# A change to a kernel

A Trainium2 kernel in Tile. Each change is traced through the code before it is run; then its result is given, and at the end why.

## The inputs

From the reference program:

~~~python
kernel_name = 'mk_decoder_postln_d2_seqx_r4_038e91'
~~~

The reference program's inputs, by name, type and shape:

~~~text
x: float32 [32, 256, 256]
ctx_1024: float32 [32, 77, 256]
mask_BxS2_ik0: int32 [32, 77]
L0_attn_Wq: float32 [256, 256]
L0_attn_bq: float32 [256]
L0_attn_Wk: float32 [256, 256]
L0_attn_bk: float32 [256]
L0_attn_Wv: float32 [256, 256]
L0_attn_bv: float32 [256]
L0_attn_Wo: float32 [256, 256]
L0_attn_bo: float32 [256]
L0_xattn_w_q: float32 [256, 256]
L0_xattn_w_kv: float32 [256, 512]
L0_xattn_w_proj: float32 [256, 256]
L0_xattn_b_proj: float32 [256]
L0_xattn_g_x: float32 [256]
L0_xattn_b_x: float32 [256]
L0_xattn_g_kv: float32 [256]
L0_xattn_b_kv: float32 [256]
L0_ffn_attn_mask: bool [1024, 1024]
L0_ffn_Wg: float32 [256, 16]
L0_ffn_Wq: float32 [16, 256, 64]
L0_ffn_bq: float32 [16, 64]
L0_ffn_Wkv: float32 [16, 256, 128]
L0_ffn_bkv: float32 [16, 128]
L0_ffn_Wo: float32 [16, 64, 256]
L0_ffn_bo: float32 [256]
L0_ffn_ln_g: float32 [256]
L0_ffn_ln_b: float32 [256]
L1_attn_g: float32 [256]
L1_attn_W_in: float32 [1024, 256]
L1_attn_W_out: float32 [256, 512]
L1_attn_conv_w: float32 [512, 4]
L1_attn_conv_b: float32 [512]
L1_attn_W_x: float32 [33, 512]
L1_attn_W_dt: float32 [512, 1]
L1_attn_b_dt: float32 [512]
L1_attn_A_log: float32 [512, 16]
L1_attn_D: float32 [512]
L1_xattn_Wq: float32 [256, 256]
L1_xattn_bq: float32 [256]
L1_xattn_Wk: float32 [256, 256]
L1_xattn_bk: float32 [256]
L1_xattn_Wv: float32 [256, 256]
L1_xattn_bv: float32 [256]
L1_xattn_Wo: float32 [256, 256]
L1_xattn_bo: float32 [256]
L1_ffn_w_gate: float32 [1024, 256]
L1_ffn_w_up: float32 [1024, 256]
L1_ffn_w_down: float32 [256, 1024]
~~~

## The kernel

This version passes the check below. Parts that the changes do not touch are left out, as marked.

~~~python
from contextlib import ExitStack
import concourse.bass as bass
import concourse.tile as tile
from concourse import mybir
from concourse.masks import make_identity
F32 = mybir.dt.float32
BF16 = mybir.dt.bfloat16
I32 = mybir.dt.int32
U32 = mybir.dt.uint32
AF = mybir.ActivationFunctionType
ALU = mybir.AluOpType
AX = mybir.AxisListType
PSUM = bass.MemoryType.PSUM
DRAM = bass.MemoryType.DRAM
P = 128
S = 32
T = 256
D = 256
NK = 77
NR = S * NK
H = 16
NCT = (NR + P - 1) // P
EPS = 1e-5
class Ctx:
    def __init__(self, tc, cpool):
        self.tc = tc
        self.nc = nc = tc.nc
        self.ident = cpool.tile([P, P], F32, name="ident")
        make_identity(nc, self.ident)
        self.nhalf = cpool.tile([P, 64], F32, name="nhalf")
        nc.gpsimd.memset(self.nhalf, -0.5)
        self.hmask = self.block_mask(cpool, 16, "hmask")
    def block_mask(self, pool, size, name):
        nc = self.nc
        n = P // size
        m = pool.tile([P, n], F32, name=name)
        nc.gpsimd.memset(m, 1.0)
        nc.gpsimd.affine_select(
            out=m, in_=m, compare_op=ALU.is_ge, fill=0.0, base=0, pattern=[[-size, n]], channel_multiplier=1
        )
        nc.gpsimd.affine_select(
            out=m, in_=m, compare_op=ALU.is_ge, fill=0.0, base=size - 1, pattern=[[size, n]], channel_multiplier=-1
        )
        return m
    def bc(self, ap, n):
        return ap.unsqueeze(2).to_broadcast([ap.shape[0], ap.shape[1], n])
    def rows(self, pool, src, n, name):
        t = pool.tile([P, n], src.dtype, name=name)
        self.nc.sync.dma_start(t, src.partition_broadcast(P))
        return t
    def col(self, pool, src, name):
        k = src.shape[0] // P
        t = pool.tile([P, k], F32, name=name)
        self.nc.sync.dma_start(t, src.rearrange("(k p) -> p k", p=P))
        return t
    def weight(self, pool, src, name, rows=P):
        k = src.shape[0] // rows
        t = pool.tile([rows, k, src.shape[1]], F32, name=name)
        self.nc.sync.dma_start(t, src.rearrange("(k p) n -> p k n", p=rows))
        return t
    def rsqrt(self, out, v, eps):
        nc = self.nc
        nc.gpsimd.tensor_scalar(out, v, 1.0, eps, op0=ALU.mult, op1=ALU.add)
        nc.gpsimd.tensor_tensor(out, out, self.nhalf[: out.shape[0], : out.shape[1]], op=ALU.pow)
    def moments(self, pool, y, k, rows=P):
        nc = self.nc
        st = pool.tile([P, k, 6], F32, name="st", bufs=3)
        mv = pool.tile([P, k, 2], F32, name="mv", bufs=3)
        for i in range(k):
            nc.vector.bn_stats(st[:rows, i, :], y[:rows, i, :])
            nc.vector.bn_aggr(mv[:rows, i, :], st[:rows, i, :])
        return mv
    def transposes(self, ps, src, k):
        for i in range(k):
            for j in range(D // P):
                self.nc.tensor.transpose(ps[:, j, i * P : (i + 1) * P], src[:, i, j * P : (j + 1) * P], self.ident)
def pipeline(gens, period):
    gens = iter(gens)
    live, rounds, more = [], 0, True
    while more or live:
        if more and rounds % period == 0:
            g = next(gens, None)
            if g is None:
                more = False
            else:
                live.append(g)
        live = [g for g in live if next(g, live) is not live]
        rounds += 1
def mm(nc, out, pairs):
    n = len(pairs)
    for i, (lhsT, rhs) in enumerate(pairs):
        nc.tensor.matmul(out, lhsT, rhs, start=(i == 0), stop=(i == n - 1))
CHUNKS = [min(P, 8 * NK - P * c) for c in range(5)]
HV = 17
def vblock_pieces():
    out = []
    for h in range(8):
        r, k = h * NK, 0
        while k < NK:
            c, p = divmod(r + k, P)
            n = min(NK - k, P - p)
            out.append((h, k, n, c, p))
            k += n
    return out
class Attention:
    def __init__(self, cx, pool, ps_sc, ps_mm, ngroup, nbuf, npr, npt):
        self.cx = cx
        self.pool = pool
        self.ps_sc, self.ps_mm = ps_sc, ps_mm
# ... lines 110 to 116 left out
        for i in range(nbuf):
            t = pool.tile([P, 2, 5, 8, HV], F32, name=f"vblk{i}", bufs=1)
# ... lines 119 to 122 left out
            t = pool.tile([P, 2, 8, NK], F32, name=f"kblk{i}", bufs=1)
            nc.gpsimd.memset(t, 0.0)
            self.kblks.append(t)
    def ones(self, t, p, n):
        nc = self.cx.nc
        tmp = self.pool.tile([P, 2], F32, name="vones", bufs=2)
# ... lines 129 to 138 left out
    def load(self, b, kd, vd):
        nc = self.cx.nc
        kb, vb = self.kblks[b % self.nbuf], self.vblks[b % self.nbuf]
        for h in range(8):
            sl = slice(16 * h, 16 * h + 16)
            nc.sync.dma_start(kb[sl, :, h, :], kd[sl, :, b * NK : (b + 1) * NK])
        for h, k, n, c, p in vblock_pieces():
            nc.sync.dma_start(
                vb[p : p + n, :, c, h, :16],
                vd[b * NK + k : b * NK + k + n, :].rearrange("k (f e d) -> k f e d", f=2, e=8)[:, :, h, :],
            )
        return kb, vb
    def scores(self, qT, kb, f, t, fill):
        cx, pool = self.cx, self.pool
        nc = cx.nc
        pr = pool.tile([P, 8, NK], F32, name="pr", bufs=self.npr)
        mx = pool.tile([P, 8], F32, name="mx", bufs=4)
        n = self.ngroup
        for g0 in range(0, 2, n):
            sc = self.ps_sc.tile([P, n, 512], F32, name="sc")
# ... lines 159 to 173 left out
        self.act(pr, pr, AF.Exp, scale=0.25)
        return pr.rearrange("p h k -> p (h k)")
    def turn(self, pr):
        nc, ident = self.cx.nc, self.cx.ident
        pT = self.pool.tile([P, 5, P], F32, name="pT", bufs=self.npt)
        tp = self.ps_mm.tile([P, 4, P], F32, name="mm")
        for c in range(4):
            nc.tensor.transpose(tp[:, c, :], pr[:, c * P : (c + 1) * P], ident)
        self.act(pT[:, 0:4, :], tp, AF.Copy)
        tq = self.ps_mm.tile([P, P], F32, name="mm")
        nc.tensor.transpose(tq[: CHUNKS[4], :], pr[:, 4 * P :], ident)
        nc.vector.tensor_copy(pT[: CHUNKS[4], 4, :], tq[: CHUNKS[4], :])
        return pT
    def attend(self, vb, pTs):
        nc = self.cx.nc
        ps = self.ps_mm.tile([P, 2, 8, HV], F32, name="mm")
# ... lines 190 to 195 left out
        sm = self.pool.tile([P, 2, 8], F32, name="sm", bufs=4)
        nc.vector.reciprocal(sm, ps[:, :, :, 16])
        o = self.pool.tile([P, 2, 8, 16], F32, name="o", bufs=1)
        nc.vector.tensor_tensor(o, ps[:, :, :, :16], sm.unsqueeze(3).to_broadcast([P, 2, 8, 16]), op=ALU.mult)
        return o.rearrange("p f h d -> p f (h d)")
    def run(self, qT, kb, vb, oT, fill=None):
# ... lines 202 to 204 left out
        for n in range(len(tiles) + self.lag):
# ... lines 206 to 209 left out
            if n >= self.lag:
# ... lines 211 to 213 left out
                if f == 1:
# ... lines 215 to 217 left out
                    ps = self.ps_mm.tile([P, 2, P], F32, name="mm")
# ... lines 219 to 222 left out
def scaled_rows(cx, pool, w, g):
    for k in range(w.shape[1]):
        cx.nc.vector.tensor_scalar(w[:, k, :], w[:, k, :], g[:, k : k + 1], None, op0=ALU.mult)
def col_bias(cx, pool, ps_mm, w, b, n, name):
    nc = cx.nc
    ps = ps_mm.tile([P, n // P], F32, name="mm")
    for m in range(n // P):
        mm(nc, ps[:, m : m + 1], [(w[:, k, m * P : (m + 1) * P], b[:, k : k + 1]) for k in range(w.shape[1])])
    t = pool.tile([P, n // P], F32, name=name)
    nc.vector.tensor_copy(t, ps)
    return t
def row_bias(cx, pool, ps_mm, w, b, name):
    nc = cx.nc
    n = w.shape[2]
    ps = ps_mm.tile([P, n], F32, name="mm")
    lhs = pool.tile([P, w.shape[1], P], F32, name=name + "l")
    nc.vector.tensor_copy(lhs, cx.bc(b, P))
    mm(nc, ps, [(lhs[:, k, :], w[:, k, :]) for k in range(w.shape[1])])
    t = pool.tile([P, n], F32, name=name)
    nc.vector.tensor_copy(t, ps)
    return t
def context_rows(cx, pool, src):
    nc = cx.nc
    ct = pool.tile([P, NCT, D], F32, name="ctrows")
    full = NR // P
    for i in range(0, full, 5):
        j = min(full, i + 5)
        nc.sync.dma_start(ct[:, i:j, :], src[i * P : j * P, :].rearrange("(i p) d -> p i d", p=P))
    nc.sync.dma_start(ct[: NR - full * P, full, :], src[full * P :, :])
    return ct
def context_transposed(cx, pool, ps_mm, ct, ctT):
    nc = cx.nc
    for i in range(NCT):
        n = min(P, NR - i * P)
        ps = ps_mm.tile([P, 2, P], F32, name="mm")
        for j in range(2):
            nc.tensor.transpose(ps[:, j, :n], ct[:n, i, j * P : (j + 1) * P], cx.ident[:n, :n])
        nc.scalar.activation(ctT[:, :, i * P : i * P + n], ps[:, :, :n], AF.Copy)
def context_values(cx, pool, ps_mm, ctT, wv, bias, vd):
    nc = cx.nc
    for i in range(NCT):
        n = min(P, NR - i * P)
        ps = ps_mm.tile([P, D], F32, name="mm")
        mm(nc, ps[:n, :], [(ctT[:, k, i * P : i * P + n], wv[:, k, :]) for k in range(2)])
        vt = pool.tile([P, D], F32, name="vt", bufs=2)
        nc.vector.tensor_tensor(vt[:n, :], ps[:n, :], bias[:n, :], op=ALU.add)
        nc.sync.dma_start(vd[i * P : i * P + n, :], vt[:n, :])
def stage12(cx, w, x, ctx2, mask, x2d, stop_at=2):
    tc, nc = cx.tc, cx.nc
    with ExitStack() as es:
        wp = es.enter_context(tc.tile_pool(name="w12", bufs=1))
        dp = es.enter_context(tc.tile_pool(name="d12", bufs=1, space=DRAM))
        ps_sc = es.enter_context(tc.tile_pool(name="ps_sc", bufs=2, space=PSUM))
        ps_mm = es.enter_context(tc.tile_pool(name="ps_mm", bufs=4, space=PSUM))
# ... lines 277 to 280 left out
        bkv = wp.tile([P, 2, D], F32, name="bkv")
# ... lines 282 to 297 left out
        kd = dp.tile([P, 2, NR], F32, name="kd12")
        m0 = wp.tile([P, NR], BF16, name="m0")
        vd = dp.tile([NR, D], F32, name="vd")
        fillc = wp.tile([P, P], BF16, name="fillc")
# ... lines 302 to 304 left out
        with tc.tile_pool(name="prep12", bufs=1) as pp:
            m1 = pp.tile([P, NR], BF16, name="m1")
            for i in range(0, NR, NR // 8):
                mi = pp.tile([P, NR // 8], I32, name="mi", bufs=2)
# ... lines 309 to 312 left out
            ctT = pp.tile([P, 2, NR], F32, name="ctT")
            full = NR // P
            mvs = pp.tile([P, NCT, 2], F32, name="mvs")
            st = pp.tile([P, NCT, 6], F32, name="stc")
# ... lines 317 to 321 left out
            rs = pp.tile([P, NCT], F32, name="rsc")
# ... lines 323 to 329 left out
            for c0 in range(0, NR, 512):
                c1 = min(NR, c0 + 512)
                kt = pp.tile([P, 2, 512], F32, name="kt", bufs=2)
                for m in range(2):
                    ps = ps_mm.tile([P, 512], F32, name="mm")
# ... lines 335 to 340 left out
        sp = es.enter_context(tc.tile_pool(name="s12", bufs=2))
        at = Attention(cx, sp, ps_sc, ps_mm, 2, 4, 4, 4)
        def batch(b):
            xin = sp.tile([P, 2, D], F32, name="xin", bufs=3)
            nc.sync.dma_start(xin, x[b].rearrange("(t p) d -> p t d", p=P))
            ps = ps_mm.tile([P, 2, T], F32, name="mm")
            cx.transposes(ps, xin, 2)
            xT = sp.tile([P, 2, T], F32, name="xT", bufs=3)
            nc.scalar.activation(xT, ps, AF.Copy)
            yield
            ps = ps_mm.tile([P, 2, T], F32, name="mm")
            for m in range(2):
                mm(nc, ps[:, m, :], [(wq[:, k, m * P : (m + 1) * P], xT[:, k, :]) for k in range(2)])
            qe = sp.tile([P, 2, T], F32, name="qe")
            qr = sp.tile([P, 2, T], F32, name="qr")
# ... lines 356 to 358 left out
            qT = sp.tile([P, 2, T], F32, name="qT")
            nc.vector.scalar_tensor_tensor(qT, qe, 1.0, qr, op0=ALU.min, op1=ALU.add)
            yield
            kk = sp.tile([P, 2, D], F32, name="kk")
            vv = sp.tile([P, 2, D], F32, name="vv")
            ke = sp.tile([P, 2, D], F32, name="ke")
            for t in range(2):
                ps = ps_mm.tile([P, 2, D], F32, name="mm")
# ... lines 367 to 373 left out
            ps = ps_mm.tile([P, 2, P], F32, name="mm")
# ... lines 375 to 377 left out
            kv = sp.tile([P, 2, P], F32, name="kv")
# ... lines 379 to 386 left out
            ps = ps_mm.tile([P, 2, D], F32, name="mm")
            for f in range(2):
                mm(nc, ps[:, f, :], [(kv[:, f, :], wo[:, f, :])])
            mb = sp.tile([P, 2, D], F32, name="mb")
            nc.scalar.activation(mb, ps, AF.Copy)
            yield
            ps = ps_mm.tile([P, 2, D], F32, name="mm")
# ... lines 394 to 396 left out
            y = sp.tile([P, 2, D], F32, name="y")
            nc.vector.tensor_tensor(y, ps, xin, op=ALU.add)
            mv = cx.moments(sp, y, 2)
            rs = sp.tile([P, 2], F32, name="rs", bufs=3)
            r2 = sp.tile([P, 2], F32, name="r2", bufs=3)
# ... lines 402 to 405 left out
            x1 = sp.tile([P, 2, D], F32, name="x1", bufs=4)
            xn = sp.tile([P, 2, D], F32, name="xn")
# ... lines 408 to 417 left out
            ps = ps_mm.tile([P, 2, T], F32, name="mm")
            cx.transposes(ps, xn, 2)
            xT = sp.tile([P, 2, T], F32, name="xT", bufs=3)
            nc.scalar.activation(xT, ps, AF.Copy)
            yield
            ps = ps_mm.tile([P, 2, T], F32, name="mm")
            for m in range(2):
                mm(nc, ps[:, m, :], [(w2q[:, k, m * P : (m + 1) * P], xT[:, k, :]) for k in range(2)])
            q2 = sp.tile([P, 2, T], F32, name="q2", bufs=3)
# ... lines 427 to 433 left out
            oT = sp.tile([P, 2, T], F32, name="oT")
            yield from at.run(q2, kb, vb, oT, fill)
            ps = ps_mm.tile([P, 2, D], F32, name="mm")
# ... lines 437 to 439 left out
            y = sp.tile([P, 2, D], F32, name="y")
            nc.vector.tensor_tensor(y, ps, x1, op=ALU.add)
            mv = cx.moments(sp, y, 2)
            rs = sp.tile([P, 2], F32, name="rs", bufs=3)
            cx.rsqrt(rs, mv[:, :, 1], EPS)
            x2 = sp.tile([P, 2, D], F32, name="x2")
# ... lines 446 to 451 left out
NT = T // 4
def stage3(cx, w, x2d, x3d):
    tc, nc = cx.tc, cx.nc
    with ExitStack() as es:
        wp = es.enter_context(tc.tile_pool(name="w3", bufs=1))
        big = es.enter_context(tc.tile_pool(name="big3", bufs=1))
        xs = big.tile([P, NT, D], F32, name="xs")
        sel = big.tile([P, NT, P], F32, name="sel")
        hg = big.tile([P, 2, NT, H, 8], F32, name="hg")
        wg = cx.weight(wp, w["f0_wg"], "wg")
        bq = cx.col(wp, w["f0_bq"], "bq3")
        bk = wp.tile([P, 8], F32, name="bk3")
        bv = wp.tile([P, 8], F32, name="bv3")
# ... lines 465 to 472 left out
        e64 = wp.tile([P, 2, 64], F32, name="e64")
        nc.vector.tensor_copy(e64, cx.bc(cx.block_mask(wp, 64, "m64"), 64))
        iota_i = wp.tile([P, S], I32, name="iota_i")
        nc.gpsimd.iota(iota_i, pattern=[[1, S]], base=0, channel_multiplier=0)
        iota = wp.tile([P, S], F32, name="iota")
        nc.vector.tensor_copy(iota, iota_i)
        with ExitStack() as ea:
            sp = ea.enter_context(tc.tile_pool(name="s3a", bufs=2))
            ps_x = ea.enter_context(tc.tile_pool(name="ps_x", bufs=2, space=PSUM))
            ps_t = ea.enter_context(tc.tile_pool(name="ps_t", bufs=1, space=PSUM))
            ps_g = ea.enter_context(tc.tile_pool(name="ps_g", bufs=2, space=PSUM))
            def choose(n0):
# ... lines 485 to 488 left out
                ps_l = ps_t.tile([P, 8, H], F32, name="ps_l")
                for n in range(0, 8, 2):
                    ps = ps_x.tile([P, 2, 2 * P], F32, name="psx")
                    cx.transposes(ps, xs[:, n0 + n : n0 + n + 2, :], 2)
                    xT = sp.tile([P, 2, 2 * P], F32, name="xT3", bufs=3)
# ... lines 494 to 497 left out
                mx = sp.tile([P, 8], F32, name="mx3")
                nc.vector.tensor_reduce(mx, ps_l, axis=AX.X, op=ALU.max)
                pb = sp.tile([P, 8, H], F32, name="pb3")
# ... lines 501 to 506 left out
                ps = ps_t.tile([P, P], F32, name="ps_p")
                nc.tensor.transpose(ps, pb.rearrange("p n h -> p (n h)"), cx.ident)
                pT = sp.tile([P, 4, S], F32, name="pT3")
                nc.vector.tensor_copy(pT.rearrange("p a s -> p (a s)"), ps)
                m8 = sp.tile([P, 4, 8], F32, name="m8")
                i8 = sp.tile([P, 4, 8], U32, name="i8")
# ... lines 513 to 515 left out
                two = sp.tile([P, 2, 4], F32, name="two")
                nc.vector.tensor_copy(two.rearrange("p j a -> p a j"), i8[:, :, 0:2])
                idx = sp.tile([P, 2, 4], F32, name="idx")
                nc.vector.tensor_tensor(idx[:, 0, :], two[:, 0, :], two[:, 1, :], op=ALU.min)
                nc.vector.tensor_tensor(idx[:, 1, :], two[:, 0, :], two[:, 1, :], op=ALU.max)
                oh = sp.tile([P, 2, 4, S], F32, name="oh")
# ... lines 522 to 528 left out
                ps = ps_t.tile([P, 2, P], F32, name="ps_o")
# ... lines 530 to 540 left out
                for n in range(n0, n0 + 8, 4):
                    for k in range(2):
                        ps = ps_g.tile([P, 4, P], F32, name="psg")
# ... lines 544 to 553 left out
        with ExitStack() as eb:
            sp = eb.enter_context(tc.tile_pool(name="s3b", bufs=2))
            ps_q = eb.enter_context(tc.tile_pool(name="ps_q", bufs=1, space=PSUM))
            ps_a = eb.enter_context(tc.tile_pool(name="ps_a", bufs=1, space=PSUM))
            ps_f = eb.enter_context(tc.tile_pool(name="ps_f", bufs=3, space=PSUM))
            def heads(q):
                wqp = sp.tile([P, 2, 2, 64], F32, name="wqp")
                wkvp = sp.tile([P, 2, 2, P], F32, name="wkvp")
                wop = sp.tile([P, D], F32, name="wop")
# ... lines 563 to 567 left out
                for i, (wt, bias) in enumerate(((wqp, bq), (wkvp[:, :, :, :64], bk), (wkvp[:, :, :, 64:], bv))):
                    ps = ps_q.tile([P, NT * 8], F32, name=f"psq{i}")
# ... lines 570 to 578 left out
                    t = sp.tile([P, NT, 2, 4], F32, name=f"qkv{i}")
# ... lines 580 to 585 left out
                pa = ps_a.tile([P, 2, 512], F32, name="pa")
                for i in range(2):
                    prod = sp.tile([P, 2, NT, 4], F32, name="prod")
# ... lines 589 to 597 left out
                mx = sp.tile([P, 4], F32, name="mxb")
# ... lines 599 to 602 left out
                pe = sp.tile([P, 4, T], F32, name="pe")
                sm = sp.tile([P, 4], F32, name="smb")
# ... lines 605 to 615 left out
                av = sp.tile([P, NT, 2, 4], F32, name="av")
                for i in range(2):
                    tt = sp.tile([P, 2, NT, 4], F32, name="tt")
# ... lines 619 to 631 left out
                for h in range(2):
                    for m in range(2):
                        ps = ps_f.tile([P, NT * 8], F32, name="psf")
# ... lines 635 to 641 left out
        with ExitStack() as ec:
            sp = ec.enter_context(tc.tile_pool(name="s3c", bufs=2))
            ps_t = ec.enter_context(tc.tile_pool(name="ps_c", bufs=4, space=PSUM))
            ps_y = ec.enter_context(tc.tile_pool(name="ps_y", bufs=2, space=PSUM))
            def back(n0):
                py = ps_y.tile([P, 4, D], F32, name="py")
                for i in range(4):
                    n = n0 + i
                    ps = ps_t.tile([P, 3, P], F32, name="ps3")
# ... lines 651 to 653 left out
                    ao = sp.tile([P, 3, P], F32, name="ao", bufs=4)
# ... lines 655 to 658 left out
                y = sp.tile([P, 4, D], F32, name="y3")
                nc.vector.tensor_tensor(y, py, xv, op=ALU.add)
                yield
                zb = sp.tile([P, 4, D], F32, name="zb")
                nc.gpsimd.tensor_tensor(zb, xv, bb.unsqueeze(1).to_broadcast([P, 4, D]), op=ALU.add)
                mv = cx.moments(sp, y, 4)
                rs = sp.tile([P, 4], F32, name="rs3")
# ... lines 666 to 674 left out
                rs = sp.tile([P, 4], F32, name="rs3")
# ... lines 676 to 685 left out
G = 2
GT = G * T
NG = S // G
NTT = GT // P
NB = 4
NS = 16
POOLED = (5, 10)
NDEC = 5
NBC = 3
NHB = 8
BIG = 12582912.0
def merge(gens):
    live = [[0, n, g] for n, g in gens]
    while live:
        e = min(live, key=lambda e: (e[0] + 0.5) / e[1])
        e[0] += 1
        if next(e[2], live) is live:
            live.remove(e)
def ternary(cx, pool, sp, ps_mm, src, name):
    nc = cx.nc
    k, n = src.shape[0] // P, src.shape[1]
    wf = sp.tile([P, k, n], F32, name="wf", bufs=1)
    nc.sync.dma_start(wf, src.rearrange("(k p) n -> p k n", p=P))
    sm = sp.tile([P, 1], F32, name="wsm")
    nc.vector.tensor_reduce(sm, wf, axis=AX.XY, op=ALU.add, apply_absolute_value=True)
    ones = sp.tile([P, P], F32, name="ones")
    nc.gpsimd.memset(ones, 1.0)
    ps = ps_mm.tile([P, 1], F32, name="mm")
    mm(nc, ps, [(ones, sm)])
    step = pool.tile([P, 1], F32, name=name + "s")
    nc.vector.tensor_scalar(step, ps, 1.0 / (k * P * n), 1e-5, op0=ALU.mult, op1=ALU.max)
    inv = sp.tile([P, 1], F32, name="winv")
    nc.vector.reciprocal(inv, step)
    nc.vector.tensor_scalar(wf, wf, inv, BIG, op0=ALU.mult, op1=ALU.add)
    nc.vector.tensor_scalar(wf, wf, BIG, 1.0, op0=ALU.subtract, op1=ALU.min)
    wt = pool.tile([P, k, n], BF16, name=name)
    nc.vector.tensor_scalar(wt, wf, -1.0, None, op0=ALU.max)
    return wt, step
def stage456(cx, w, x3d, out, stop_at=6):
    tc, nc = cx.tc, cx.nc
    with ExitStack() as es:
        wp = es.enter_context(tc.tile_pool(name="w4", bufs=1))
        dp = es.enter_context(tc.tile_pool(name="d4", bufs=1, space=DRAM))
        dq = es.enter_context(tc.tile_pool(name="dq4", bufs=2, space=DRAM))
# ... lines 730 to 732 left out
        cw = cx.weight(wp, w["m_cw"], "cw")
        cb = cx.col(wp, w["m_cb"], "cb")
        wdt = cx.col(wp, w["m_wdt"], "wdt")
        bdt = cx.col(wp, w["m_bdt"], "bdt")
        dcol = cx.col(wp, w["m_d"], "dcol")
        am = cx.weight(wp, w["m_alog"], "am")
        scaled_rows(cx, wp, win, cx.col(wp, w["m_g"], "mg"))
        nc.scalar.activation(am, am, AF.Exp)
        nc.vector.tensor_scalar(am, am, -1.0, None, op0=ALU.mult)
        taps = wp.tile([P, NB, 4, P], F32, name="taps")
# ... lines 743 to 748 left out
        dmat = wp.tile([P, NB, P], F32, name="dmat")
        nc.gpsimd.tensor_tensor(dmat, cx.ident.unsqueeze(1).to_broadcast([P, NB, P]), cx.bc(dcol, P), op=ALU.mult)
        edt = wp.tile([33, P], F32, name="edt")
        nc.gpsimd.memset(edt, 0.0)
        nc.gpsimd.memset(edt[32:33, :], 1.0)
# ... lines 754 to 757 left out
        kd = dp.tile([P, 2, NR], F32, name="kd")
        vd = dp.tile([NR, D], F32, name="vd5")
        with ExitStack() as ep:
            pp = ep.enter_context(tc.tile_pool(name="prep4", bufs=1))
            ps_mm = ep.enter_context(tc.tile_pool(name="ps_p4", bufs=4, space=PSUM))
# ... lines 763 to 767 left out
            ctT = pp.tile([P, 2, NR], F32, name="ctT5")
            context_transposed(cx, pp, ps_mm, ct, ctT)
            for c0 in range(0, NR, 512):
                c1 = min(NR, c0 + 512)
                kt = pp.tile([P, 2, 512], F32, name="kt5", bufs=2)
                for m in range(2):
                    ps = ps_mm.tile([P, 512], F32, name="mm")
# ... lines 775 to 783 left out
        sp = es.enter_context(tc.tile_pool(name="s4", bufs=2))
        ps_h = es.enter_context(tc.tile_pool(name="ps_h4", bufs=2, space=PSUM))
        ps_sc = es.enter_context(tc.tile_pool(name="ps_s5", bufs=2, space=PSUM))
        ps_mm = es.enter_context(tc.tile_pool(name="ps_m4", bufs=2, space=PSUM))
        ps_b = es.enter_context(tc.tile_pool(name="ps_b4", bufs=2, space=PSUM))
        at = Attention(cx, sp, ps_sc, ps_mm, 1, 2, 3, 2)
        decays = [sp.tile([P, G, T], F32, name=f"decay{i}", bufs=1) for i in range(NDEC)]
        padded = [sp.tile([P, G, T + 3], F32, name=f"padded{i}", bufs=1) for i in range(2)]
# ... lines 792 to 794 left out
        of = out.rearrange("s t d -> (s t) d")
        st = {}
        def group_rows(dram, g):
            return dram[g * GT : (g + 1) * GT, :].rearrange("(i p) d -> p i d", p=P)
        free, edge = [], [None]
        def after_ins(ins, prev):
            tc.add_manual_dep(
                ins.ins,
                prev.ins.name,
                mybir.DependencyInfo(mybir.DependencyClass.NoSync, mybir.DependencyReason.DATA),
                reason="function tables",
            )
        def act(*args, **kwargs):
            r = nc.scalar.activation(*args, **kwargs)
            if edge[0] is not None:
                after_ins(r, edge[0])
            free.append(r)
            return r
        def silu(jobs):
            prev = edge[0]
            for n, (o, i, scale) in enumerate(jobs):
                r = nc.scalar.activation(o, i, AF.Silu, scale=scale)
                for q in free if n == 0 else [prev]:
                    after_ins(r, q)
                prev = r
            free.clear()
            edge[0] = nc.scalar.preload_act_table_set("natural_log_exp_and_others")
            after_ins(edge[0], prev)
        def turned(src, name, bufs, pool):
            t = sp.tile([P, 2, GT], F32, name=name, bufs=bufs)
            for k in range(2):
                ps = pool.tile([P, NTT, P], F32, name="mm")
                for i in range(NTT):
                    nc.tensor.transpose(ps[:, i, :], src[:, i, k * P : (k + 1) * P], cx.ident)
                yield
                act(t[:, k, :], ps.rearrange("p i t -> p (i t)"), AF.Copy)
            return t
        def norm(y):
            mv = cx.moments(sp, y, NTT)
            rs = sp.tile([P, NTT], F32, name="rs4")
            nm = sp.tile([P, NTT], F32, name="nm4")
            cx.rsqrt(rs, mv[:, :, 1], EPS)
            nc.gpsimd.tensor_tensor(nm, mv[:, :, 0], rs, op=ALU.mult)
            nc.gpsimd.tensor_scalar(nm, nm, -1.0, 0.0, op0=ALU.mult, op1=ALU.add)
            yield
            for i in range(NTT):
                act(y[:, i, :], y[:, i, :], AF.Identity, bias=nm[:, i : i + 1], scale=rs[:, i : i + 1])
        def before(g):
            x = sp.tile([P, NTT, D], F32, name="x3", bufs=1)
            nc.sync.dma_start(x, group_rows(xf, g))
            yield
            ss = sp.tile([P, NTT], F32, name="ss")
            ps = ps_b.tile([P, D], F32, name="mm")
# ... lines 848 to 855 left out
            xc = sp.tile([P, NB, GT], F32, name="xc", bufs=1)
            for m in range(NB):
                ps = ps_b.tile([P, GT], F32, name="mm")
# ... lines 859 to 863 left out
                ps = ps_b.tile([P, GT], F32, name="mm")
# ... lines 865 to 871 left out
            sz = sp.tile([P, NB, GT], F32, name="sz", bufs=1)
            def zblock(m):
                ps = ps_b.tile([P, GT], F32, name="mm")
                mm(nc, ps, [(win[:, k, (NB + m) * P : (NB + m + 1) * P], xT[:, k, :]) for k in range(2)])
                return ps
            zs = [zblock(0), zblock(1)]
            yield
            def gates():
                for m in range(2):
                    yield sz[:, m, :], zs[m], 1.0
                    zs.append(zblock(m + 2))
                for m in range(NB):
                    yield xc[:, m, :], xc[:, m, :], 1.0
                for m in range(2, 4):
                    yield sz[:, m, :], zs[m], 1.0
            silu(gates())
            zd = dq.tile([P, NB, GT], F32, name="zd", bufs=3)
            nc.sync.dma_start(zd, sz)
            yield
            ps = ps_b.tile([33, GT], F32, name="mm")
            mm(nc, ps, [(wx[:, m, :], xc[:, m, :]) for m in range(NB)])
            yield
            pm = sp.tile([33, GT], F32, name="pm", bufs=1)
            act(pm, ps, AF.Copy)
            bd = dq.tile([NS, GT], F32, name="bd")
            nc.sync.dma_start(bd, pm[0:NS, :])
            bcs = []
            for c in range(NS):
                bc = sp.tile([P, GT], F32, name="bc", bufs=NBC)
                nc.sync.dma_start(bc, bd[c : c + 1, :].partition_broadcast(P).rearrange("p a t -> p (a t)"))
                bcs.append(bc)
            ps = ps_b.tile([P, NTT, 33], F32, name="mm")
            for i in range(NTT):
                nc.tensor.transpose(ps[:, i, :], pm[:, i * P : (i + 1) * P], cx.ident[:33, :33])
            ct = sp.tile([P, NTT, 33], F32, name="ct")
            nc.vector.tensor_copy(ct, ps)
            yield
            ld = sp.tile([P, GT], F32, name="ld", bufs=1)
            ps = ps_b.tile([P, GT], F32, name="mm")
            mm(nc, ps, [(edt, pm)])
            yield
            act(ld, ps, AF.Copy)
            st[g] = (zd, xc, bcs, ct, [step_size(ld, xc, m) for m in range(NB)])
        def step_size(ld, xc, m):
            lg = sp.tile([P, GT], F32, name="lg", bufs=1)
            dt = sp.tile([P, G, T], F32, name="dt", bufs=NB + 1)
            e = dt.rearrange("p b t -> p (b t)")
            u = wt = sp.tile([P, GT], F32, name="u", bufs=NB + 1)
            act(e, ld, AF.Abs, bias=bdt[:, m : m + 1], scale=wdt[:, m : m + 1])
            act(e, e, AF.Exp, scale=-1.0)
            act(wt, e, AF.Identity, bias=1.0)
            act(lg, wt, AF.Ln)
            yield
            nc.vector.scalar_tensor_tensor(e, wt, 1.0, e, op0=ALU.subtract, op1=ALU.subtract)
            act(wt, ld, AF.Relu, bias=bdt[:, m : m + 1], scale=wdt[:, m : m + 1])
            nc.gpsimd.tensor_tensor(lg, lg, wt, op=ALU.add)
            yield
            nc.vector.tensor_tensor(e, lg, e, op=ALU.subtract)
            nc.gpsimd.tensor_tensor(u, e, xc[:, m, :], op=ALU.mult)
            return dt, u
        def scan(g):
            zd, xc, bcs, ct, steps = st[g]
            acc = sp.tile([P, NTT, NB * P], F32, name="acc", bufs=1)
            def skip():
                for i in range(NTT):
                    ps = ps_h.tile([P, NB * P], F32, name="hT")
                    for m in range(NB):
                        nc.tensor.matmul(
                            ps[:, m * P : (m + 1) * P], xc[:, m, i * P : (i + 1) * P], dmat[:, m, :], start=True, stop=True
                        )
                    act(acc[:, i, :], ps, AF.Copy)
                    yield
            def gather(s, hs):
                for i in range(NTT):
                    ps = ps_h.tile([P, NB * P], F32, name="hT")
                    for m in range(NB):
                        nc.tensor.transpose(ps[:, m * P : (m + 1) * P], hs[m][:, i * P : (i + 1) * P], cx.ident)
                    c = ct[:, i, NS + s : NS + s + 1]
                    if s in POOLED:
                        hc = sp.tile([P, NB * P], F32, name="hc", bufs=2)
                        act(hc, ps, AF.Copy, scale=c)
                        nc.gpsimd.tensor_tensor(acc[:, i, :], acc[:, i, :], hc, op=ALU.add)
                    else:
                        nc.vector.scalar_tensor_tensor(acc[:, i, :], ps, c, acc[:, i, :], op0=ALU.mult, op1=ALU.add)
                    yield
            if g == 0:
                ready = []
                for m in range(NB):
                    ready.append((yield from steps[m]))
            else:
                ready = steps
            coming = []
            def next_steps():
                for gen in st[g + 1][4]:
                    coming.append((yield from gen))
                    yield
                st[g + 1] = st[g + 1][:4] + (coming,)
            pending, nxt = skip(), iter(())
            for s in range(NS):
                hs = []
                if s == NS - 1 and g + 1 < NG:
                    nxt = next_steps()
                for m in range(NB):
                    dt, u = ready[m]
                    a = decays[m % len(decays)]
                    act(a[:, :, 1:], dt[:, :, 1:], AF.Exp, scale=am[:, m, s : s + 1])
                    bu = sp.tile([P, GT], F32, name="bu", bufs=3)
                    nc.gpsimd.tensor_tensor(bu, u, bcs[s], op=ALU.mult)
                    h = sp.tile([P, GT], F32, name="h", bufs=NHB)
                    hs.append(h)
                    nc.vector.tensor_tensor_scan(
                        h, a.rearrange("p b t -> p (b t)"), bu, 0.0, op0=ALU.mult, op1=ALU.add
                    )
                    next(pending, None)
                    yield
                    for _ in range(3):
                        next(nxt, None)
                pending = gather(s, hs)
            for _ in nxt:
                yield
            for _ in pending:
                yield
            st[g] = (zd, acc)
        def after(g):
            zd, acc = st.pop(g)
            sz = sp.tile([P, NB, GT], F32, name="sz", bufs=1)
            nc.sync.dma_start(sz, zd)
            x = sp.tile([P, NTT, D], F32, name="xr", bufs=1)
            nc.sync.dma_start(x, group_rows(xf, g))
            for m in range(NB):
                ps = ps_mm.tile([P, GT], F32, name="mm")
                for i in range(NTT):
                    nc.tensor.transpose(ps[:, i * P : (i + 1) * P], acc[:, i, m * P : (m + 1) * P], cx.ident)
                nc.vector.tensor_tensor(sz[:, m, :], ps, sz[:, m, :], op=ALU.mult)
                yield
            for i in range(0, NTT, 2):
                ps = ps_mm.tile([P, 2, D], F32, name="mm")
# ... lines 1009 to 1018 left out
            q = sp.tile([P, 2, GT], F32, name="q5", bufs=1)
            for m in range(2):
                ps = ps_mm.tile([P, GT], F32, name="mm")
# ... lines 1022 to 1025 left out
            for bi in range(G):
                b = g * G + bi
                kb, vb = at.load(b, kd, vd)
                oT = sp.tile([P, 2, T], F32, name="oT", bufs=1)
                yield from at.run(q[:, :, bi * T : (bi + 1) * T], kb, vb, oT)
                ps = ps_mm.tile([P, 2, D], F32, name="mm")
# ... lines 1032 to 1040 left out
            mx = sp.tile([P, NTT], F32, name="mx6")
            iv = sp.tile([P, NTT], F32, name="iv6")
# ... lines 1043 to 1045 left out
            cg = sp.tile([P, NTT], F32, name="cg")
            cu = sp.tile([P, NTT], F32, name="cu")
            nc.vector.tensor_scalar(cg, mx, sg, None, op0=ALU.mult)
            nc.vector.tensor_scalar(cu, mx, su, None, op0=ALU.mult)
            xq = sp.tile([P, NTT, D], F32, name="q5", bufs=1)
# ... lines 1051 to 1053 left out
            xqT = sp.tile([P, 2, GT], BF16, name="xqT", bufs=1)
            for k in range(2):
                ps = ps_mm.tile([P, NTT, P], F32, name="mm")
# ... lines 1057 to 1061 left out
            def inner(wt, i, half):
                ps = ps_mm.tile([P, 512], F32, name="mm")
                mm(
                    nc,
                    ps,
                    [(xqT[:, k, i * P : (i + 1) * P], wt[:, k, half * 512 : half * 512 + 512]) for k in range(2)],
                )
                return ps
            for i0 in range(0, NTT, 2):
                jobs = [(i0, 0), (i0, 1), (i0 + 1, 0), (i0 + 1, 1)]
                gt = sp.tile([P, 2, 2, 512], F32, name="gt", bufs=1)
                pss = [inner(wg, *jobs[0]), inner(wg, *jobs[1])]
                yield
                def gates():
                    for n, (i, half) in enumerate(jobs):
                        yield gt[:, i - i0, half, :], pss[n], cg[:, i : i + 1]
                        if n < 2:
                            pss.append(inner(wg, *jobs[n + 2]))
                silu(gates())
                yield
                for i in (i0, i0 + 1):
# ... lines 1083 to 1087 left out
                    m2 = sp.tile([P, 1], F32, name="m2")
                    r2 = sp.tile([P, 1], F32, name="r2s")
# ... lines 1090 to 1097 left out
                    guT = sp.tile([P, 8, P], BF16, name="guT", bufs=1)
                    for half in range(2):
                        ps = ps_mm.tile([P, 4, P], F32, name="mm")
# ... lines 1101 to 1106 left out
                    ps = ps_mm.tile([P, D], F32, name="mm")
# ... lines 1108 to 1112 left out
        n_after = {4: 13, 5: 44, 6: 82}[stop_at]
        at.act = act
        edge[0] = nc.scalar.preload_act_table_set("natural_log_exp_and_others")
        for step in range(NG + 2):
            gens = []
            if 0 <= step - 1 < NG:
                gens.append((NS * NB + NTT, scan(step - 1)))
            if step >= 2:
                gens.append((n_after, after(step - 2)))
            if step < NG:
                gens.append((26, before(step)))
            merge(gens)
def bf16_parts(c):
    import numpy as np
    out, r = [], float(np.float32(c))
    for _ in range(3):
        u = np.array([r], np.float32).view(np.uint32)
        u = (u + 0x7FFF + ((u >> 16) & 1)) & np.uint32(0xFFFF0000)
        v = float(u.view(np.float32)[0])
        out.append(v)
        r -= v
    assert r == 0.0
    return out
# ... lines 1136 to 1190 left out
def tile_kernel(tc, w, out):
    with ExitStack() as es:
        cpool = es.enter_context(tc.tile_pool(name="const", bufs=1))
        dram = es.enter_context(tc.tile_pool(name="between", bufs=1, space=DRAM))
        cx = Ctx(tc, cpool)
        x2d = dram.tile([S, T, D], F32, name="x2d")
        x3d = dram.tile([S, T, D], F32, name="x3d")
        stage12(cx, w, w["x"], w["ctx"], w["mask"], x2d)
        stage3(cx, w, x2d, x3d)
        stage456(cx, w, x3d, out)
def kernel(**inputs):
# ... lines 1202 to 1206 left out
    for name, a in laid_out(inputs).items():
        arrays[f"in_{name}_dram"] = a
        w[name] = nc.dram_tensor(f"in_{name}_dram", a.shape, mybir.dt.from_np(a.dtype), kind="ExternalInput").ap()
    out = nc.dram_tensor("out_0_dram", (S, T, D), mybir.dt.from_np(np.dtype("float32")), kind="ExternalOutput").ap()
# ... lines 1211 to 1215 left out
~~~

## The check

Each version is built for the chip and then run in the instruction-level simulator with its race detector on. The run must end, and the outputs must be finite and agree with the reference within bounds. A version can fail by a data race, a semaphore race, a deadlock, NaN or inf, wrong values, a read of memory that it has not written, or a refusal by the build. The simulator fills memory that was never written with NaN and refuses most reads of bytes that still belong to an earlier tile. Tile gives a tile its slot at its first write; tiles of one tag take their slots in the order in which the code first writes them, while other ready work may be reordered; a deadlock over slots is found when the kernel is built.

## Change 1, to the kernel above

~~~diff
--- before.py
+++ after.py
@@ -690,16 +690,18 @@
 NB = 4
 NS = 16
 POOLED = (5, 10)
+LATE = 2.1
+EARLY = -0.2
 NDEC = 5
 NBC = 3
 NHB = 8
 BIG = 12582912.0
 def merge(gens):
-    live = [[0, n, g] for n, g in gens]
+    live = [[0, *g] for g in gens]
     while live:
-        e = min(live, key=lambda e: (e[0] + 0.5) / e[1])
+        e = min(live, key=lambda e: e[1] + e[2] * (e[0] + 0.5) / e[3])
         e[0] += 1
-        if next(e[2], live) is live:
+        if next(e[4], live) is live:
             live.remove(e)
 def ternary(cx, pool, sp, ps_mm, src, name):
     nc = cx.nc
@@ -732,8 +734,6 @@
         wx = cx.weight(wp, w["m_wxT"], "wx")
         cw = cx.weight(wp, w["m_cw"], "cw")
         cb = cx.col(wp, w["m_cb"], "cb")
-        wdt = cx.col(wp, w["m_wdt"], "wdt")
-        bdt = cx.col(wp, w["m_bdt"], "bdt")
         dcol = cx.col(wp, w["m_d"], "dcol")
         am = cx.weight(wp, w["m_alog"], "am")
         scaled_rows(cx, wp, win, cx.col(wp, w["m_g"], "mg"))
@@ -748,9 +748,12 @@
         )
         dmat = wp.tile([P, NB, P], F32, name="dmat")
         nc.gpsimd.tensor_tensor(dmat, cx.ident.unsqueeze(1).to_broadcast([P, NB, P]), cx.bc(dcol, P), op=ALU.mult)
-        edt = wp.tile([33, P], F32, name="edt")
-        nc.gpsimd.memset(edt, 0.0)
-        nc.gpsimd.memset(edt[32:33, :], 1.0)
+        pm = wp.tile([34, GT], F32, name="pm")
+        nc.gpsimd.memset(pm, 1.0)
+        wdt = wp.tile([34, NB * P], F32, name="wdt")
+        nc.gpsimd.memset(wdt, 0.0)
+        nc.sync.dma_start(wdt[32:33, :], w["m_wdt"].unsqueeze(0))
+        nc.sync.dma_start(wdt[33:34, :], w["m_bdt"].unsqueeze(0))
         wq = cx.weight(wp, w["x1_wqT"], "wq5")
         wo = cx.weight(wp, w["x1_woT"], "wo5")
         bq = cx.col(wp, w["x1_bq"], "bq5")
@@ -891,8 +894,7 @@
             ps = ps_b.tile([33, GT], F32, name="mm")
             mm(nc, ps, [(wx[:, m, :], xc[:, m, :]) for m in range(NB)])
             yield
-            pm = sp.tile([33, GT], F32, name="pm", bufs=1)
-            act(pm, ps, AF.Copy)
+            act(pm[:33, :], ps, AF.Copy)
             bd = dq.tile([NS, GT], F32, name="bd")
             nc.sync.dma_start(bd, pm[0:NS, :])
             bcs = []
@@ -902,29 +904,25 @@
                 bcs.append(bc)
             ps = ps_b.tile([P, NTT, 33], F32, name="mm")
             for i in range(NTT):
-                nc.tensor.transpose(ps[:, i, :], pm[:, i * P : (i + 1) * P], cx.ident[:33, :33])
+                nc.tensor.transpose(ps[:, i, :], pm[:33, i * P : (i + 1) * P], cx.ident[:33, :33])
             ct = sp.tile([P, NTT, 33], F32, name="ct")
             nc.vector.tensor_copy(ct, ps)
             yield
-            ld = sp.tile([P, GT], F32, name="ld", bufs=1)
-            ps = ps_b.tile([P, GT], F32, name="mm")
-            mm(nc, ps, [(edt, pm)])
-            yield
-            act(ld, ps, AF.Copy)
-            st[g] = (zd, xc, bcs, ct, [step_size(ld, xc, m) for m in range(NB)])
-        def step_size(ld, xc, m):
+            st[g] = (zd, xc, bcs, ct, [step_size(xc, m) for m in range(NB)])
+        def step_size(xc, m):
+            ps = ps_h.tile([P, GT], F32, name="hT")
+            mm(nc, ps, [(wdt[:, m * P : (m + 1) * P], pm)])
             lg = sp.tile([P, GT], F32, name="lg", bufs=1)
             dt = sp.tile([P, G, T], F32, name="dt", bufs=NB + 1)
             e = dt.rearrange("p b t -> p (b t)")
-            u = wt = sp.tile([P, GT], F32, name="u", bufs=NB + 1)
-            act(e, ld, AF.Abs, bias=bdt[:, m : m + 1], scale=wdt[:, m : m + 1])
+            u = sp.tile([P, GT], F32, name="u", bufs=NB + 1)
+            act(e, ps, AF.Abs)
             act(e, e, AF.Exp, scale=-1.0)
-            act(wt, e, AF.Identity, bias=1.0)
-            act(lg, wt, AF.Ln)
-            yield
-            nc.vector.scalar_tensor_tensor(e, wt, 1.0, e, op0=ALU.subtract, op1=ALU.subtract)
-            act(wt, ld, AF.Relu, bias=bdt[:, m : m + 1], scale=wdt[:, m : m + 1])
-            nc.gpsimd.tensor_tensor(lg, lg, wt, op=ALU.add)
+            act(u, e, AF.Identity, bias=1.0)
+            act(lg, u, AF.Ln)
+            yield
+            nc.vector.scalar_tensor_tensor(e, u, 1.0, e, op0=ALU.subtract, op1=ALU.subtract)
+            nc.vector.scalar_tensor_tensor(lg, ps, 0.0, lg, op0=ALU.max, op1=ALU.add)
             yield
             nc.vector.tensor_tensor(e, lg, e, op=ALU.subtract)
             nc.gpsimd.tensor_tensor(u, e, xc[:, m, :], op=ALU.mult)
@@ -1113,15 +1111,12 @@
         n_after = {4: 13, 5: 44, 6: 82}[stop_at]
         at.act = act
         edge[0] = nc.scalar.preload_act_table_set("natural_log_exp_and_others")
-        for step in range(NG + 2):
-            gens = []
-            if 0 <= step - 1 < NG:
-                gens.append((NS * NB + NTT, scan(step - 1)))
-            if step >= 2:
-                gens.append((n_after, after(step - 2)))
-            if step < NG:
-                gens.append((26, before(step)))
-            merge(gens)
+        gens = []
+        for g in range(NG):
+            gens.append((g + 1.0, 1.0, NS * NB + 2 * NTT, scan(g)))
+            gens.append((g + LATE, 1.0, n_after, after(g)))
+            gens.append((g + EARLY, 1.0, 26, before(g)))
+        merge(gens)
 def bf16_parts(c):
     import numpy as np
     out, r = [], float(np.float32(c))
~~~

### Trace

**Step 1. The hunks.**
- `merge`: entries become `[count, start, span, n, gen]`, key `start + span*(count+0.5)/n`; constants `LATE = 2.1`, `EARLY = -0.2`.
- Column tiles `wdt`, `bdt` removed.
- `edt` removed. `pm` becomes one tile `[34, GT]` in `wp`, memset to 1.0. New `wdt` `[34, 512]`, zeroed, rows 32 and 33 loaded by DMA.
- `before`: writes `pm[:33, :]`; tag `pm` in `sp` gone.
- `before`: transpose reads `pm[:33]`; `ld` and its matmul removed (one yield fewer). `step_size` takes a PSUM tile of tag `hT` in `ps_h` and holds it across a yield.
- Driver: all 48 generators go into one `merge`; scan count 72 instead of 68.

**Step 2. Operands and values.** `wdt[:, m*P:(m+1)*P]` and `pm` both start at partition 0 with K = 34. The output `[128, 512]` fp32 is one bank. Rows 0 to 31 of `wdt` are zero, row 32 is the scale, and row 33 is the bias against the ones in `pm` row 33, which `act(pm[:33, :], ...)` leaves alone. The product equals `wdt*ld + bdt`. `scalar_tensor_tensor(lg, ps, 0.0, lg, max, add)` has one PSUM input and computes `relu(z) + lg`, as the removed pair did. Every row is written before it is read. This closes.

**Step 3. Turn positions.** A generator's turn number c (from 0) comes at:
- `scan(g)`: g + 1 + (c+0.5)/72
- `after(g)`: g + 2.1 + (c+0.5)/82
- `before(g)`: g − 0.2 + (c+0.5)/26

Yields in `scan`: 16·4 = 64 in the main loop, one per m. The old constant 68 adds 4 for the last gather. The `nxt` yields: each `step_size` gives 2 yields plus the yield in `next_steps`, 12 in all, and 4 trips of `range(3)` consume all 12, so `for _ in nxt` adds none. `scan(0)` has 8 more turns at the front (4 steps × 2 yields).

**Step 4. Are the dictionary entries there in time?** Part of `before` is left out, so its turn count is taken as about 26. Then `before(g)` ends near g + 0.8 and sets `st[g]` ahead of `scan(g)` at g + 1.007.
`next_steps` in `scan(g)` is first advanced at turn 61, position g + 1.854; `before(g+1)` ended near g + 1.8. In `scan(0)` it is later still.
`scan(g)` sets `st[g] = (zd, acc)` at turn 68, g + 1.951; for g = 0 at turn 76, 2.0625. `after(0)` pops at 2.106. In order.

**Step 5. The single `pm`.** `before(g+2)` rewrites `pm` near its end, about g + 2.7. The reads by `step_size` for group g+1 are traced by g + 1.9 (2.0 for g = 0). Each read sees its own group's rows; Tile orders the accesses.

**Step 6. Overlap of `scan(0)` and `scan(1)`.** `scan(0)` turn 72 is at 2.00694 and `scan(1)` turn 0 is at 2 + 0.5/72, the same value up to rounding. In `scan(0)`, loop index j = 4s+m runs at turn 8+j, so j = 63 is turn 71. Turn 72 runs the last three `next(nxt)`, which end on the `yield` after the fourth step, then `for _ in nxt` executes `st[g + 1] = st[g + 1][:4] + (coming,)`. The list holds `scan(0)` first, so a tie goes to it. In doubles, 2 + 1/144 is computed as 1 + 72.5/72 and as 2 + 0.5/72; a last-bit difference in the wrong direction would hand `scan(1)` generator objects and stop the build in Python. That is left as possible only.

**Step 7. `acc`, `bufs=1`, across that overlap.** `scan(1)` turn 0 creates `acc`, then `next(pending)` runs `skip` for i = 0: an `hT` tile, four matmuls, and `act(acc[:, 0, :], ps, AF.Copy)`. This first write needs the one slot, held by `acc(0)`. That is released only after `after(0)` has transposed it in its first four turns, 2.106 to 2.143. Those need the last gather of `scan(0)`, turns 72 to 75.
Trace order of `hT` tiles around 2.0, assuming the tie goes to `scan(0)`:
- A: gather(0) i=0 (turn 72)
- B: skip(1) i=0
- C: gather(0) i=1
- D: skip(1) i=1
- E: gather(0) i=2
- F: skip(1) i=2
- G: gather(0) i=3

`ps_h` has `bufs=2`, and tiles of one tag are first written in code order.

**Step 8. Running the slots.** A takes slot 1; its reader `scalar_tensor_tensor(acc[:, 0, :], ps, c, ...)` (s = 15 is not in `POOLED`) runs on `acc(0)` and frees it. B takes slot 2; its only reader is the copy into `acc(1)`, which waits for the `acc` slot, so B stays. C takes slot 1 and is freed. D's matmuls read `xc(1)` and `dmat`, both ready, and take slot 1; its reader is the copy into `acc(1)[:, 1, :]`, which also waits for the slot. Both slots are now held by B and D. E must come after D and needs a slot. `acc(0)` cannot be released until E and G have been accumulated and `after(0)` has read it. So E waits for B or D, these wait for the `acc` slot, and that waits for E: a cycle. If rounding flips some ties, the order shifts by one place, yet turns 0 and 1 of `scan(1)` (2.007, 2.021) still precede turns 74 and 75 of `scan(0)` (2.035, 2.049). The cycle does not depend on the ties.

**Step 9. How did the old order avoid this?** Each `merge` ended before the next began, so all gathers of `scan(g)` were traced before any `skip` of `scan(g+1)`. Blocked `skip` tiles could then hold `hT` harmlessly, because `after` uses `ps_mm`. The global merge removes that separation for g = 0, where the 8 extra turns push the tail past 2.0. For g ≥ 1 the scan ends at g + 1.951 and no overlap arises.

**Step 10. `hT` held by `step_size`.** For g = 0 the steps run one after another, with one tile live at a time in this tag. In `next_steps`, three advances finish a whole step inside one turn, so its tile is read before the next gather tile is created. One gather tile plus one step tile fit in two slots.

**Step 11. Other places.** `sz` and `xc` with `bufs=1` are also shifted by `EARLY` and `LATE`: `before(2)` writes `sz` around 2.4, while `after(0)` uses its `sz` from 2.106 and into left-out lines, which are not guessed at. Space: `pm` moves pools, `wdt` adds 2 KiB, `ld` frees 2 KiB; the PSUM pools stay at 8 banks.

**Step 12. Weighing.** The arithmetic and operands of the new step-size path hold. The tie in step 6 could stop tracing with a Python error, but it is only possible. The slot cycle of step 8 between `hT` and `acc` follows from printed lines on every schedule, and a deadlock over slots is found at build. The forecast is a deadlock.

Verdict before the run: it deadlocks (chance of passing: 6 in 100).

### Result

The version deadlocked.

~~~text
DeadlockException: Deadlock detected!
Tile xr_14875 (needed by I-14876, InstDMACopy from kernel.py::998) is waiting for a slot of tag 'xr' (without tag= or offset=, a tile's tag is its name) of pool 's4' (bufs=1); all of that tag's slots are held by xr_13290.
Tile x3_16069 (needed by I-16070, InstDMACopy from kernel.py::847) is waiting for a slot of tag 'x3' (without tag= or offset=, a tile's tag is its name) of pool 's4' (bufs=1); all of that tag's slots are held by x3_14484.
Tile xc_13100 (needed by I-13262, InstActivation from kernel.py::811) is waiting for a slot of tag 'xc' (without tag= or offset=, a tile's tag is its name) of pool 's4' (bufs=1); all of that tag's slots are held by xc_12197.
Tile mm_13446 (needed by I-13447, InstMatmult from kernel.py::92) is waiting for a slot of tag 'mm' (without tag= or offset=, a tile's tag is its name) of pool 'ps_b4' (bufs=2); all of that tag's slots are held by mm_13235, mm_13371.
Tile acc_13171 (needed by I-13182, InstActivation from kernel.py::811) is waiting for a slot of tag 'acc' (without tag= or offset=, a tile's tag is its name) of pool 's4' (bufs=1); all of that tag's slots are held by acc_12201.
Tile mm_13316 (needed by I-13317, InstMatmult from kernel.py::1002) is waiting for a slot of tag 'mm' (without tag= or offset=, a tile's tag is its name) of pool 'ps_m4' (bufs=2); all of that tag's slots are held by mm_13292, mm_13309.
Tile hT_13201 (needed by I-13202, InstMatmult from kernel.py::946) is waiting for a slot of tag 'hT' (without tag= or offset=, a tile's tag is its name) of pool 'ps_h4' (bufs=2); all of that tag's slots are held by hT_13177, hT_13195.
Tile h_13243 (needed by I-13244, InstTensorScalarPtr from kernel.py::980) is waiting for a slot of tag 'h' (without tag= or offset=, a tile's tag is its name) of pool 's4' (bufs=8); all of that tag's slots are held by h_13067, h_13091, h_13120, h_13144, h_13175, h_13193, h_13210, h_13227.
[cut]
~~~

## Trying a fix

Step 8's cycle: `hT_13201` (I-13202, line 946, `gather`) waits on `hT_13177` and `hT_13195`; `acc_13171` (I-13182) waits on `acc_12201`. The message is cut. Step 9's eight extra turns need a share of `scan(0)`'s span; more `hT` slots would exceed PSUM.

~~~diff
--- before.py
+++ after.py
@@ -1114,5 +1114,5 @@
         gens = []
         for g in range(NG):
-            gens.append((g + 1.0, 1.0, NS * NB + 2 * NTT, scan(g)))
+            gens.append((g + 1.0, 1.0, NS * NB + 2 * NTT + (0 if g else 2 * NB), scan(g)))
             gens.append((g + LATE, 1.0, n_after, after(g)))
             gens.append((g + EARLY, 1.0, 26, before(g)))
~~~

With 80 as its count, `scan(0)` reaches turn 75 at 1.944 and stores `st[0]` at 1.956, before `scan(1)` starts at 2.007. Blocked `skip` tiles then cannot precede a gather that frees `acc`. `next_steps` starts at 1.869, likely after `before(1)` ends. No space is added. The remaining risk is a second cycle through left-out turns of `before` and `after`, or their real turn counts; the printed order makes passing more likely than not. Chance of passing: 77 in 100.

The patched version passed the check.

The pass bears out the cause: with eight turns added to the count of `scan(0)`, the slot cycle is gone, so the patch cures the fault; it was not run on a chip. What it gives up is the overlap in trace order of the tail of `scan(0)` with the head of `scan(1)`. The separation rests on trace positions. The forecast guessed at left-out lines for the end of `before(1)`.

## Why change 1 failed

The rule comes from the check: tiles of one tag are first written in code order. When all slots of a tag are held by tiles whose readers wait for the slot of another tile, every later tile of that tag is therefore blocked, including those that must run before that slot is freed.

Before the change, `merge(gens)` ran once per step, so every gather of a group was traced before the next group's `skip`.

On a chip. The build stops while the instructions are being ordered, so no program exists and nothing reaches a chip.

The trace in hindsight. Step 8 decided it, and the message shows both waits of its cycle. Step 9's contrast also holds: giving `scan(0)` a count that includes its extra turns was enough.

Step 6's doubt is settled for the failing version: tracing reached scheduling, so no Python error occurred. In the patched version that tie does not arise.

Steps 4 and 5 rested on a guessed 26 turns for `before`; the pass agrees with their order but does not prove the count. Step 11 left `sz` and `xc` open. The message lists an `xc` wait, likely downstream, and the patched version passed with those tiles untouched.

To carry over. When a change lets the generators of consecutive groups overlap in trace order, list the tiles of each shared tag across the overlap. Check whether all slots can be held by tiles whose readers wait for a slot of another tag that is freed only through later tiles of that same tag.
